# Causal masking of the row-maximum scores moved from TensorE to VectorE, with the SBUF layout shifted to match

A Trainium2 kernel in raw Bass, reviewed for correctness before it was run.

## The reference

~~~python
import numpy as np
import jax
import jax.numpy as jnp
def _softmax(x, axis=-1):
    return jax.nn.softmax(x, axis=axis)
def _gelu(x):
    return jax.nn.gelu(x, approximate=True)
def _silu(x):
    return jax.nn.silu(x)
def _sigmoid(x):
    return jax.nn.sigmoid(x)
def _layernorm(x, axis=-1, eps=1e-05):
    m = jnp.mean(x, axis=axis, keepdims=True)
    v = jnp.var(x, axis=axis, keepdims=True)
    return (x - m) / jnp.sqrt(v + eps)
def _scatter_add(tgt, idx, src, axis=0):
    return tgt.at[idx].add(src)
def _segment_sum(src, seg, n):
    return jax.ops.segment_sum(src, seg, n)
kernel_name = 'mk_recurrent_d1_jaxref_r4_6f8e87'
def setup_inputs(seed: int=0):
    np.random.seed(seed)
    _w = jnp.asarray
    def _L0_attn_setup():
        import jax, jax.numpy as jnp
        import numpy as np
        B, N, H = (1, 1024, 512)
        NH, HD = (16, H // 16)
        WINDOW = 1024
        EPS = 1e-06
        THETA = 10000.0
        NEG = -1e+30
        def rmsnorm(x, w):
            var = jnp.mean(jnp.square(x.astype(jnp.float32)), axis=-1, keepdims=True)
            return (x * jax.lax.rsqrt(var + EPS)).astype(w.dtype) * w
        def rotate_half(x):
            x1, x2 = (x[..., :x.shape[-1] // 2], x[..., x.shape[-1] // 2:])
            return jnp.concatenate((-x2, x1), axis=-1)
        key = jax.random.key(seed)
        k1, k2, k3 = jax.random.split(key, 3)
        x = jax.random.normal(k1, (B, N, H), dtype=jnp.float32)
        w_qkv = jax.random.normal(k2, (H, 3 * H), dtype=jnp.float32) * (1.0 / np.sqrt(H))
        w_out = jax.random.normal(k3, (H, H), dtype=jnp.float32) * (1.0 / np.sqrt(H))
        q_gamma = jnp.ones((HD,), dtype=jnp.float32)
        k_gamma = jnp.ones((HD,), dtype=jnp.float32)
        return {'x': x, 'w_qkv': w_qkv, 'w_out': w_out, 'q_gamma': q_gamma, 'k_gamma': k_gamma}
    _L0_attn_in = _L0_attn_setup()
    def _L0_ffn_setup():
        import jax, jax.numpy as jnp
        import numpy as np
        DIM = 512
        HID = 1408
        ZERO_POINT = 128.0
        def _qlinear(x, wq, scale):
            W = (wq.astype(jnp.float32) - ZERO_POINT) * scale[:, None]
            return jnp.einsum('bsd,hd->bsh', x, W)
        key = jax.random.key(seed)
        ks = jax.random.split(key, 7)
        B, S = (4, 512)
        sg = jax.random.uniform(ks[1], (HID,)) * (0.02 / np.sqrt(DIM)) + 0.0001
        su = jax.random.uniform(ks[3], (HID,)) * (0.02 / np.sqrt(DIM)) + 0.0001
        sd = jax.random.uniform(ks[5], (DIM,)) * (0.02 / np.sqrt(HID)) + 0.0001
        return {'x': jax.random.normal(ks[0], (B, S, DIM), dtype=jnp.float32), 'wq_gate': jax.random.randint(ks[2], (HID, DIM), 0, 64, dtype=jnp.int32), 's_gate': sg, 'wq_up': jax.random.randint(ks[4], (HID, DIM), 0, 64, dtype=jnp.int32), 's_up': su, 'wq_down': jax.random.randint(ks[6], (DIM, HID), 0, 64, dtype=jnp.int32), 's_down': sd}
    _L0_ffn_in = _L0_ffn_setup()
    _d = {'L0_attn_x': _L0_attn_in['x'], 'L0_attn_w_qkv': _L0_attn_in['w_qkv'], 'L0_attn_w_out': _L0_attn_in['w_out'], 'L0_attn_q_gamma': _L0_attn_in['q_gamma'], 'L0_attn_k_gamma': _L0_attn_in['k_gamma'], 'L0_ffn_wq_gate': _L0_ffn_in['wq_gate'], 'L0_ffn_s_gate': _L0_ffn_in['s_gate'], 'L0_ffn_wq_up': _L0_ffn_in['wq_up'], 'L0_ffn_s_up': _L0_ffn_in['s_up'], 'L0_ffn_wq_down': _L0_ffn_in['wq_down'], 'L0_ffn_s_down': _L0_ffn_in['s_down']}
    _x0 = _d['L0_attn_x']
    _d['L0_attn_x'] = jax.random.normal(jax.random.fold_in(jax.random.key(seed), 1), (4, 512, 512), dtype=_x0.dtype)
    del _x0
    return _d
def reference(L0_attn_x, L0_attn_w_qkv, L0_attn_w_out, L0_attn_q_gamma, L0_attn_k_gamma, L0_ffn_wq_gate, L0_ffn_s_gate, L0_ffn_wq_up, L0_ffn_s_up, L0_ffn_wq_down, L0_ffn_s_down):
    def _L0_attn_ref(x, w_qkv, w_out, q_gamma, k_gamma):
        import jax, jax.numpy as jnp
        import numpy as np
        B, N, H = (1, 1024, 512)
        NH, HD = (16, H // 16)
        WINDOW = 1024
        EPS = 1e-06
        THETA = 10000.0
        NEG = -1e+30
        def rmsnorm(x, w):
            var = jnp.mean(jnp.square(x.astype(jnp.float32)), axis=-1, keepdims=True)
            return (x * jax.lax.rsqrt(var + EPS)).astype(w.dtype) * w
        def rotate_half(x):
            x1, x2 = (x[..., :x.shape[-1] // 2], x[..., x.shape[-1] // 2:])
            return jnp.concatenate((-x2, x1), axis=-1)
        b, n, _ = x.shape
        qkv = jnp.einsum('bnh,hm->bnm', x, w_qkv)
        q, k, v = jnp.split(qkv, 3, axis=-1)
        q = q.reshape(b, n, NH, HD).transpose(0, 2, 1, 3)
        k = k.reshape(b, n, NH, HD).transpose(0, 2, 1, 3)
        v = v.reshape(b, n, NH, HD).transpose(0, 2, 1, 3)
        q = rmsnorm(q, q_gamma)
        k = rmsnorm(k, k_gamma)
        inv_freq = 1.0 / THETA ** (jnp.arange(0, HD, 2, dtype=jnp.float32) / HD)
        t = jnp.arange(n, dtype=jnp.float32)
        freqs = t[:, None] * inv_freq[None, :]
        emb = jnp.concatenate((freqs, freqs), axis=-1)
        cos = jnp.cos(emb)[None, None, :, :]
        sin = jnp.sin(emb)[None, None, :, :]
        q = q * cos + rotate_half(q) * sin
        k = k * cos + rotate_half(k) * sin
        kv_len = k.shape[-2]
        q_idx = jnp.arange(n)[:, None] + (kv_len - n)
        k_idx = jnp.arange(kv_len)[None, :]
        mask = (q_idx >= k_idx) & (q_idx - k_idx <= WINDOW)
        scores = jnp.einsum('bhqd,bhkd->bhqk', q, k) / np.sqrt(HD)
        scores = jnp.where(mask[None, None, :, :], scores, NEG)
        attn = jax.nn.softmax(scores, axis=-1)
        out = jnp.einsum('bhqk,bhkd->bhqd', attn, v)
        out = out.transpose(0, 2, 1, 3).reshape(b, n, H)
        return jnp.einsum('bnh,hm->bnm', out, w_out)
    def _L0_ffn_ref(x, wq_gate, s_gate, wq_up, s_up, wq_down, s_down):
        import jax, jax.numpy as jnp
        import numpy as np
        DIM = 512
        HID = 1408
        ZERO_POINT = 128.0
        def _qlinear(x, wq, scale):
            W = (wq.astype(jnp.float32) - ZERO_POINT) * scale[:, None]
            return jnp.einsum('bsd,hd->bsh', x, W)
        gate = _qlinear(x, wq_gate, s_gate)
        gate = jax.nn.silu(gate)
        up = _qlinear(x, wq_up, s_up)
        return _qlinear(gate * up, wq_down, s_down)
    x = L0_attn_x
    xn = _layernorm(x, axis=-1)
    s = _L0_attn_ref(xn, L0_attn_w_qkv, L0_attn_w_out, L0_attn_q_gamma, L0_attn_k_gamma)
    g = _silu(_L0_ffn_ref(xn, L0_ffn_wq_gate, L0_ffn_s_gate, L0_ffn_wq_up, L0_ffn_s_up, L0_ffn_wq_down, L0_ffn_s_down))
    x = x + s * g
    return x
_drawn_inputs = setup_inputs
def setup_inputs(seed=0):
    import zlib
    import numpy as np
    out = dict(_drawn_inputs(seed))
    spreads = {'L0_attn_q_gamma': (1.0, 0.6), 'L0_attn_k_gamma': (1.0, 0.6)}
    factors = {'L0_attn_w_qkv': 8.0,
     'L0_attn_w_out': 8.0,
     'L0_ffn_s_gate': 8.0,
     'L0_ffn_s_up': 8.0,
     'L0_ffn_s_down': 8.0}
    for name, (base, spread) in spreads.items():
        noise = np.random.default_rng([zlib.crc32(name.encode()), seed]).standard_normal(out[name].shape)
        drawn = base * np.exp(spread * noise) if base else spread * noise
        out[name] = jnp.asarray(drawn.astype(out[name].dtype))
    for name, factor in factors.items():
        out[name] = (out[name] * factor).astype(out[name].dtype)
    return out
~~~

## The kernel before

This version passed the check below.

Parts that the change does not touch are left out, as marked.

~~~python
from contextlib import ExitStack
import numpy as np
import concourse.bass as bass
from concourse import mybir
ALU = mybir.AluOpType
ACT = mybir.ActivationFunctionType
AX = mybir.AxisListType
F32 = mybir.dt.float32
F32R = mybir.dt.float32r
BF16 = mybir.dt.bfloat16
I32 = mybir.dt.int32
B, N, H = 4, 512, 512
NH = 16
HD = H // NH
P = 128
TB = N // P
KT = H // P
G = 4
HG = NH // G
GC = HG * HD
HID = 1408
MT = HID // P
LN_EPS, RMS_EPS, THETA, NEG, ZERO = 1e-5, 1e-6, 10000.0, -1e30, 128.0
SCALE = 1.0 / float(np.sqrt(HD))
VW = 2 * HD + 1
KS = 3 * HD
VR = 4
ST_OPS = [[(0, 0, 512)], [(1, 0, 384), (3, 384, 128)], [(2, 0, 256)]]
TURN = ()
SM_OPS = [[(0, 1, 2, 3)], [(0, 1), (2, 3)], [(0,), (1,), (2,), (3,)], [(0,), (1,), TURN, (2,), (3,)]]
SM_BASE = [sum(len(o) for o in SM_OPS[:t]) for t in range(TB)]
SM_UNIT = sum(len(o) for o in SM_OPS)
NOP = len(ST_OPS)
ST_W = [sum(o[2] for o in ops) for ops in ST_OPS]
ST_AT = [sum(ST_W[:e]) for e in range(NOP)]
UO = HG * NOP
RING = 4
AT_CG, AT_QST, AT_MX = 129152 // 4, 146016 // 4, 195424 // 4
HELD_B = AT_CG - 65536 // 4 - MT * N
HELD_C = AT_QST - AT_CG - 6 * H
HELD_D = AT_MX - AT_QST - 2 * MT * N
HALVES = 2 * MT
FIRST, PER_BEAT = -3, (2, 2, 2, 2, 2, 2, 2, 2, 1, 2, 1, 2)
CHUNKS = ((0, 1, 2), (3, 4, 5), (6, 7, 8), (9, 10))
def wait(eng, sem, value):
    if isinstance(value, int) and value <= 0:
        return
    eng.wait_ge(sem, value)
def wait_slot(eng, sem, n, pos, ring=2):
    value = n - pos if pos < ring - 1 else n - ring + 1
    if isinstance(value, int) and value <= 0:
        return
    eng.wait_ge(sem, value)
def build(nc, x, w_qkv, w_out, q_gamma, k_gamma, w_gu, s_gate, s_up, w_down, s_down,
          cos_tab, sin_tab, ident, ident_b, mask_s, mask_t, s_dram, rd_dram, wg_dram, hf_dram, out):
    top = ExitStack()
    with top:
        def sem(name):
            return top.enter_context(nc.semaphore(name))
        def tiles(stack):
            def sb(name, shape, dt=F32):
                return stack.enter_context(nc.sbuf_tensor(name, shape, dt))
            return sb
        psum = [top.enter_context(nc.psum_tensor(f"bank{n}", [P, 512], F32)) for n in range(8)]
        QKV_PS, GU_PS, X_PS, W_PS, ST_PS, PV_PS = psum[0], psum[1], psum[2:4], psum[4], psum[5:7], psum[7]
        DN_PS = psum[0:4]
        pa = ExitStack()
        sb = tiles(pa)
        wq_h = sb("wq_h", [P, KT, G * 3 * GC], F32R)
        wq_l = sb("wq_l", [P, KT, G * 3 * GC], F32R)
        wo_h = sb("wo_h", [P, KT, H], F32R)
        wo_l = sb("wo_l", [P, KT, H], F32R)
        xnt_h = sb("xnt_h", [P, KT, N], F32R)
        xnt_l = sb("xnt_l", [P, KT, N], F32R)
        xr = sb("xr", [P, TB, H])
        with ExitStack() as early:
            stage = tiles(early)("stage", [P, KT, G * 3 * GC + H])
        on_h = sb("on_h", [P, G, N], F32R)
        on_l = sb("on_l", [P, G, N], F32R)
        oh = sb("oh", [P, N])
        ol = sb("ol", [P, N])
        rdb = sb("rdb", [P, N])
        on = sb("on", [P, N])
        oraw = sb("oraw", [VW, HG, N])
        s_sb = sb("s_sb", [P, 2, H])
        den16 = sb("den16", [P, HG * TB])
        rd16 = sb("rd16", [P, HG * TB])
        idf = sb("idf", [P, P])
        idr = sb("idr", [P, P], F32R)
        idb = sb("idb", [P, P], BF16)
        msk_s = sb("msk_s", [P, P], BF16)
        msk_t = sb("msk_t", [P, P], BF16)
        gam = sb("gam", [P, 2, HD])
        cg = sb("cg", [P, TB, 2, HD])
        sg = sb("sg", [P, TB, 2, HD])
        half = sb("half", [P, 8])
        st6 = sb("st6", [P, 2, 8])
        mv = sb("mv", [P, 2, 8])
        ve = sb("ve", [P, 2, 8])
        rstd = sb("rstd", [P, 2, 8])
        sq = sb("sq", [P, 2, 2 * HG, HD + 1])
        ss = sb("ss", [P, 2, 8])
        rr = sb("rr", [P, 2, 8])
        qn = sb("qn", [P, 2, 2, HG, HD])
        ra = sb("ra", [P, 1, 2, HG, HD])
        rb = sb("rb", [P, 1, 2, HG, HD])
        ctab, stab = rb[:, 0, 0], rb[:, 0, 1]
        qp = sb("qp", [P, 2, 2 * GC])
        tt = sb("tt", [P, 2, HG, 6, HD], F32R)
        qst = sb("qst", [P, 2, HG, N], F32R)
        kst = sb("kst", [P, 2, HG, N], F32R)
        va = sb("va", [P, VR, TB, HG, VW], F32R)
        mx = sb("mx", [P, HG * TB])
        mrow0 = sb("mrow0", [TB, P], F32R)
        mrow = sb("mrow", [(HG - 1) * TB, P], F32R)
        pf = sb("pf", [P, sum(ST_W)])
        ph = sb("ph", [P, sum(ST_W)], F32R)
        pl = sb("pl", [P, sum(ST_W)], F32R)
        wgu = sb("wgu", [P, RING, KT, P], F32R)
        g2 = sb("g2", [P, 2, N])
        sgu = sb("sgu", [P, 2, MT])
        hsc = sb("hsc", [P, 2, MT])
        sdb = sb("sdb", [P, H])
        pa.close()
        tl = ExitStack()
        sb = tiles(tl)
        wd = sb("wd", [P, MT, H], F32R)
        ht_h0 = sb("ht_h0", [P, MT, N], F32R)
        held_a = sb("held_a", [P, 2 * KT * G * 3 * GC - 2 * MT * N + 2 * KT * H])
        ht_l0 = sb("ht_l0", [P, MT, N], F32R)
        held_b = sb("held_b", [P, HELD_B])
        yt = sb("yt", [P, 2, H])
        gt = sb("gt", [P, 2, H])
        res = sb("res", [P, 2, H])
        held_c = sb("held_c", [P, HELD_C])
        ht_h1 = sb("ht_h1", [P, MT, N], F32R)
        ht_l1 = sb("ht_l1", [P, MT, N], F32R)
        held_d = sb("held_d", [P, HELD_D])
        xs = sb("xs", [P, TB, 2, H])
        tl.close()
        tr = ExitStack()
        sb = tiles(tr)
        wd_raw = sb("wd_raw", [P, MT, H], I32)
        held_f = sb("held_f", [P, 65536 // 4 - MT * H])
        hf_raw0 = sb("hf_raw0", [P, MT, N])
        held_g = sb("held_g", [P, AT_QST - 65536 // 4])
        hf_raw1 = sb("hf_raw1", [P, MT, N])
        tr.close()
        ht_h, ht_l, hf_raw = (ht_h0, ht_h1), (ht_l0, ht_l1), (hf_raw0, hf_raw1)
        id_in, c_in = sem("id_in"), sem("c_in")
        w_in = [sem(f"w_in{g}") for g in range(G + 1)]
        w_hi, w_lo = sem("w_hi"), sem("w_lo")
        idr_ok, ones_ok, tab_c, tab_ok = sem("idr_ok"), sem("ones_ok"), sem("tab_c"), sem("tab_ok")
        x_in = [sem(f"x_in{t}") for t in range(TB)]
        ln_s, ln_a, ln_v, ln_r = sem("ln_s"), sem("ln_a"), sem("ln_v"), sem("ln_r")
        xn_ok, xt_full, xt_hi, xt_lo = sem("xn_ok"), sem("xt_full"), sem("xt_hi"), sem("xt_lo")
        qkv_full, sq_ok, vh_ok, ss_ok, rr_ok = (sem(n) for n in ("qkv_full", "sq_ok", "vh_ok", "ss_ok", "rr_ok"))
        qn_ok, vl_ok, rope_ok, qp_ok = (sem(n) for n in ("qn_ok", "vl_ok", "rope_ok", "qp_ok"))
        th_ok, tl_ok, tq_full, tk_full = (sem(n) for n in ("th_ok", "tl_ok", "tq_full", "tk_full"))
        tq_ev, tk_ev = sem("tq_ev"), sem("tk_ev")
        sm_full, sm_ok, mt_full, mt_ok, m_in = (sem(n) for n in ("sm_full", "sm_ok", "mt_full", "mt_ok", "m_in"))
        m0_in = sem("m0_in")
        st_full, p_ok, pl_ok, pv_ok, o_ev = (sem(n) for n in ("st_full", "p_ok", "pl_ok", "pv_ok", "o_ev"))
# ... lines 164 to 180 left out
        LAST = B * G - 1
        SPLIT_AT = (-8, -6, -5, -4, -3)
        LOAD_AT, DOWN_AT = 57, 64
        def halves(c):
            b, rel = divmod(c - FIRST, 16)
            if rel >= len(PER_BEAT) or not 0 <= b < B:
                return []
            first = HALVES * b + sum(PER_BEAT[:rel])
# ... lines 189 to 191 left out
            return found[0] if found else None
        def there(index, count):
            return not isinstance(index, int) or 0 <= index < count
        SM_A, SM_B, SM_C = [(0,), (0,), (0,), (0, 1)], [(), (1,), (1,), (3,)], [(), (), (2, 3), (4,)]
        SM_T = [(), (), (), (2,)]
        NB = B * G * TB
        def at(c, first):
            d, t = divmod(c - first, 16)
            return (d, t) if t < TB else (0, None)
        def ln_at(r, c):
            if isinstance(r, int) and r == 0 and c < TB - 8:
                return 0, c + 8
            b, t = r + 1 + c // 16, c % 16 - 4
            t = t if 0 <= t < TB else None
            return (b, t) if there(b, B) else (b, None)
        def sm_count(r, c):
            return SM_UNIT * 4 * r + SM_UNIT * (c // 4) + SM_BASE[c % 4]
        def int_at(q):
            a = q % 2
            return pf[:, a * N:(a + 1) * N] if q < 6 else stage[:, 0, (2 + a) * N:(3 + a) * N]
        def early_m(c):
            n = c - LOAD_AT - 2
            return () if n < 0 else range(0, 3) if n == 0 else range(min(2 * n + 1, MT), min(2 * n + 3, MT))
        def load_x(eng, b, t):
            eng.dma_start(xr[:, t, :], x[b, t * P:(t + 1) * P, :]
                          if isinstance(b, int) else
                          x[bass.ds(b, 1), t * P:(t + 1) * P, :].rearrange("o p d -> (o p) d")
                          ).then_inc(x_in[t], 16)
        @block.sync
        def _(sp):
            def load_w(g):
                sp.dma_start(stage[:, :, g * 3 * GC:(g + 1) * 3 * GC],
                             w_qkv[:, :, g * 3 * GC:(g + 1) * 3 * GC]).then_inc(w_in[g], 16)
            load_x(sp, 0, 0)
            load_w(0)
            sp.dma_start(idf[:], ident).then_inc(id_in, 16)
            load_x(sp, 0, 1)
            for dst, src in ((ctab, cos_tab), (stab, sin_tab), (gam[:, 0, :], q_gamma.to_broadcast([P, HD])),
                             (gam[:, 1, :], k_gamma.to_broadcast([P, HD])), (idb[:], ident_b),
                             (msk_s[:], mask_s), (msk_t[:], mask_t)):
                sp.dma_start(dst, src).then_inc(c_in, 16)
            load_x(sp, 0, 2)
            load_w(1)
            load_x(sp, 0, 3)
            for g in range(2, G):
                load_w(g)
            sp.dma_start(stage[:, :, G * 3 * GC:], w_out).then_inc(w_in[G], 16)
            sp.dma_start(sgu[:, 0, :], s_gate).then_inc(sc_in, 16)
            sp.dma_start(sgu[:, 1, :], s_up).then_inc(sc_in, 16)
            sp.dma_start(sdb[:], s_down.to_broadcast([P, H])).then_inc(sd_in, 16)
            def int_load(q):
                wait(sp, wgc_ok, q - 1)
                if q == 6:
                    sp.wait_ge(w_lo, G + 1)
                sp.dma_start(int_at(q).bitcast(I32), w_gu[q]).then_inc(wi_in[q % 2], 16)
            def scratch_store(q):
                sp.wait_ge(wgc_ok, q + 1)
                sp.dma_start(wg_dram[q], wgu[:, q % RING].rearrange("p k n -> p (k n)").bitcast(F32)
                             ).then_inc(wg_out[q % RING], 16)
            def scratch_load(qq):
                s = qq % RING
                wait(sp, gu_full, qq - RING + 1)
                wait(sp, wg_out[s], 16 * len(range(s, HALVES, RING)))
                sp.dma_start(wgu[:, s].rearrange("p k n -> p (k n)").bitcast(F32), wg_dram[qq % HALVES]
                             ).then_inc(wg_in[s], 16)
            def next_load(qq):
                if qq is not None and HALVES <= qq + RING < HALVES * B:
                    scratch_load(qq + RING)
            def first_batch(qq):
                if qq is not None and qq < HALVES:
                    scratch_store(qq)
                    if qq + 2 < HALVES:
                        int_load(qq + 2)
            def hidden_store(qq):
                if qq is not None and qq % 2:
                    n = qq // 2
                    sp.wait_ge(hf_ok, n + 1)
                    sp.dma_start(hf_dram[n // MT, n % MT], g2[:, n % 2, :]).then_inc(hf_out[n % 2], 16)
            def load_wd(m):
                sp.dma_start(wd_raw[:, m, :], w_down[m]).then_inc(wd_in[m], 16)
            def load_hf(b, m):
                sp.dma_start(hf_raw[b % 2][:, m, :], hf_dram[b, m]).then_inc(hf_in[m], 16)
            for q in range(2):
                int_load(q)
# ... lines 276 to 284 left out
            def den_in(i):
                sp.wait_ge(rd_ok, i + 1)
                sp.dma_start(rd_dram[0:1, :].rearrange("o (p n) -> (o p) n", n=HG * TB),
                             rd16[:]).then_inc(rd_out, 16)
            def den_back(i):
                sp.wait_ge(rd_out, 16 * (i + 1))
                wait(sp, on_ok, i)
                sp.dma_start(rdb[:], rd_dram.rearrange("o (h n) -> (o h) n", h=HG).rearrange(
                    "h (o n) -> h o n", o=1).to_broadcast([HG, HD, N])).then_inc(rb_in, 16)
            def m0_out(r, c, par):
                wait(sp, sm_ok, sm_count(r, c) + 3)
                sp.dma_start(qst[KS:KS + 1, par, 0:1, :].bitcast(F32).rearrange(
                    "o h (t n) -> o (h t) n", t=TB), mrow0[:].bitcast(F32)).then_inc(m0_in, 16)
            def m_out(r, c, par):
                sp.wait_ge(mt_ok, 4 * r + c // 4 + 1)
                sp.dma_start(qst[KS:KS + 1, par, 1:HG, :].bitcast(F32).rearrange(
                    "o h (t n) -> o (h t) n", t=TB), mrow[:].bitcast(F32)).then_inc(m_in, 16)
            def s_store(b, t):
                sp.wait_ge(s_ev, 4 * b + t + 1)
                dst = s_dram[b, t * P:(t + 1) * P, :] if isinstance(b, int) else \
                    s_dram[bass.ds(b, 1), t * P:(t + 1) * P, :].rearrange("o p d -> (o p) d")
                sp.dma_start(dst, s_sb[:, t % 2, :]).then_inc(s_out[t % 2], 16)
            def beat(r, c):
# ... lines 308 to 346 left out
            def load_xs(b, t):
                rows = slice(t * P, (t + 1) * P)
                for a, src in ((0, x), (1, s_dram)):
                    v = src[b, rows, :] if isinstance(b, int) else \
                        src[bass.ds(b, 1), rows, :].rearrange("o p d -> (o p) d")
# ... lines 352 to 385 left out
        def _(pool):
            pool.memset(kst[KS:KS + 1, :, :, :].bitcast(F32), 1.0).then_inc(ones_ok, 1)
            pool.wait_ge(ones_ok, 1)
            pool.memset(half[:], -0.5).then_inc(ones_ok, 1)
# ... lines 390 to 392 left out
            def tables():
                pool.wait_ge(c_in, 16 * 7)
                for a in range(2):
                    for t in range(TB):
# ... lines 397 to 424 left out
            def out_sum(i):
                wait(pool, og_in, 16 * 2 * HG * (i + 1))
                wait(pool, onl_ok, i)
                pool.tensor_tensor(on[:], oh[:], ol[:], ALU.add).then_inc(os_ok, 1)
            def norm(i):
                pool.wait_ge(os_ok, i + 1)
# ... lines 431 to 451 left out
        def _(act):
# ... lines 453 to 475 left out
            def t_high(n, s):
# ... lines 477 to 480 left out
                act.activation(tt[:, s, :, 1:6:4, :], v, ACT.Copy).then_inc(th_ok, 1)
            def q_evac(n, par, t):
                if t == 0:
                    wait(act, st_full, NOP * (n - 5) + 1)
                act.wait_ge(tq_full, n + 1)
                act.activation(qst[0:KS, par, :, t * P:(t + 1) * P],
                               W_PS[0:KS, :].rearrange("p (h n) -> p h n", h=HG), ACT.Copy).then_inc(tq_ev, 1)
            def k_evac(n, par, t):
                act.wait_ge(tk_full, n + 1)
                act.activation(kst[0:KS, par, :, t * P:(t + 1) * P],
                               W_PS[0:KS, :].rearrange("p (h n) -> p h n", h=HG), ACT.Copy).then_inc(tk_ev, 1)
            def exps(j, c, e):
                w, tile = ST_W[e], slice(ST_AT[e], ST_AT[e] + ST_W[e])
                bank = ST_PS[(NOP * c + e) % 2]
                n = NOP * j + e
                act.wait_ge(st_full, n + 1)
                wait(act, pv_ok, n - NOP + 1)
                if n == 0:
                    act.wait_ge(wgc_ok, 6)
                act.activation(pf[:, tile], bank[:, 0:w], ACT.Exp, scale=SCALE)
                act.activation(ph[:, tile], bank[:, 0:w], ACT.Exp, scale=SCALE).then_inc(p_ok, 1)
            def o_evac(j, i, h):
                wait(act, pv_ok, NOP * (j + 1))
# ... lines 504 to 507 left out
            def o_high(i, g):
                act.wait_ge(on_ok, i + 1)
                act.activation(on_h[:, g, :], on[:], ACT.Copy).then_inc(onh_ok, 1)
            def m_evac(i, par):
                act.wait_ge(mt_full, i + 1)
                wait(act, m_in, 16 * i)
# ... lines 514 to 600 left out
        def _(dve):
# ... lines 602 to 610 left out
            def ln_stats(b, t):
# ... lines 612 to 618 left out
                dve.wait_ge(ln_a, n + 1)
                dve.tensor_scalar(ve[:, s, 0:1], mv[:, s, 1:2], LN_EPS, None, ALU.add).then_inc(ln_v, 1)
            def ln_apply(b, t):
                n = 4 * b + t
# ... lines 623 to 632 left out
            def squares(n, s):
                dve.wait_ge(sq_ok, n + 1)
                wait(dve, rr_ok, n - 1)
                dve.tensor_reduce(ss[:, s, :], sq[:, s], AX.X, ALU.add).then_inc(ss_ok, 1)
            def unit_rms(n, s, v, t):
                dve.wait_ge(rr_ok, n + 1)
                wait(dve, rope_ok, n - 1)
                dve.wait_ge(vh_ok, n + 1)
                dve.tensor_tensor(qn[:, s].rearrange("p a h d -> p (a h) d"),
                                  QKV_PS[:, 0:2 * GC].rearrange("p (h d) -> p h d", d=HD),
                                  rr[:, s, :].rearrange("p (h o) -> p h o", o=1).to_broadcast([P, 2 * HG, HD]),
                                  ALU.mult).then_inc(qn_ok, 1)
                dve.tensor_tensor(va[:, v, t, :, HD:2 * HD],
                                  QKV_PS[:, 2 * GC:3 * GC].rearrange("p (h d) -> p h d", d=HD),
                                  va[:, v, t, :, 0:HD].bitcast(F32), ALU.subtract).then_inc(vl_ok, 1)
            def rope_sum(n, s):
                dve.wait_ge(rope_ok, n + 1)
                wait(dve, tl_ok, n - 1)
                wait(dve, th_ok, n - 1)
                dve.tensor_tensor(qp[:, s, :], ra[:, 0].rearrange("p a h d -> p (a h d)"),
                                  rb[:, 0].rearrange("p a h d -> p (a h d)"), ALU.add).then_inc(qp_ok, 1)
            def t_low(n, s):
                dve.wait_ge(th_ok, n + 1)
                dve.tensor_tensor(tt[:, s, :, 2:5:2, :], qp[:, s, :].rearrange("p (a h d) -> p h a d", a=2, h=HG),
                                  tt[:, s, :, 0:4:3, :].bitcast(F32), ALU.subtract).then_inc(tl_ok, 1)
            def p_low(j, e):
                tile = slice(ST_AT[e], ST_AT[e] + ST_W[e])
                dve.wait_ge(p_ok, NOP * j + e + 1)
                dve.tensor_tensor(pl[:, tile], pf[:, tile], ph[:, tile].bitcast(F32),
                                  ALU.subtract).then_inc(pl_ok, 1)
            def maxima(r, c, ops):
                qb, w = c % 4, (c % 4 + 1) * P
                for o in ops:
                    if o >= len(SM_OPS[qb]):
                        continue
                    heads = SM_OPS[qb][o]
                    if qb == 0 and o == 0:
                        wait(dve, mt_full, 4 * r + c // 4)
                    wait(dve, sm_full, sm_count(r, c) + o + 1)
                    bank = X_PS[(sm_count(0, c) + o) % 2]
                    if heads == TURN:
                        wait(dve, m0_in, 16 * (4 * r + c // 4))
                        dve.tensor_scalar(mrow0[:], bank[0:TB, 0:P], -1.0, None, ALU.mult).then_inc(sm_ok, 1)
                        continue
                    h0 = heads[0]
                    dve.tensor_reduce(mx[:].rearrange("p (h t) -> p h t", t=TB)[:, h0:h0 + len(heads), qb],
                                      bank[:, 0:len(heads) * w].rearrange(
                                          "p (h n) -> p h n", n=w), AX.X, ALU.max).then_inc(sm_ok, 1)
            def recip(i):
                wait(dve, d_in, 16 * (i + 1))
                wait(dve, rd_out, 16 * i)
                dve.reciprocal(rd16[:], den16[:]).then_inc(rd_ok, 1)
            def o_low(i, g):
                dve.wait_ge(onh_ok, i + 1)
                dve.tensor_tensor(on_l[:, g, :], on[:], on_h[:, g, :].bitcast(F32),
                                  ALU.subtract).then_inc(onl_ok, 1)
            def gated(qq):
                if qq is None:
                    return
                n, m = qq // 2, qq // 2 % MT
                dve.wait_ge(gu_full, qq + 1)
                dve.wait_ge(th_gate, n + 1)
                if qq % 2 == 0:
                    dve.scalar_tensor_tensor(g2[:, n % 2, :], g2[:, n % 2, :], 1.0, GU_PS[:],
                                             ALU.add, ALU.mult).then_inc(ga_ok, 1)
                else:
                    wait(dve, sc_ok, 2)
                    dve.wait_ge(ga_ok, n + 1)
                    dve.scalar_tensor_tensor(g2[:, n % 2, :], GU_PS[:], hsc[:, 1, m:m + 1], g2[:, n % 2, :],
                                             ALU.mult, ALU.mult).then_inc(hf_ok, 1)
            def gu_weights(qq):
                if qq is None or qq >= HALVES:
                    return
                s = qq % RING
                dve.wait_ge(wi_in[qq % 2], 16 * (qq // 2 + 1))
                wait(dve, gu_full, qq - RING + 1)
                wait(dve, wg_out[s], 16 * (qq // RING))
                dve.tensor_scalar(wgu[:, s].rearrange("p k n -> p (k n)"), int_at(qq).bitcast(I32),
                                  -ZERO, None, ALU.add).then_inc(wgc_ok, 1)
            def wd_weights(m):
                dve.wait_ge(wd_in[m], 16)
                dve.tensor_scalar(wd[:, m, :], wd_raw[:, m, :], -ZERO, None, ALU.add).then_inc(wd_ok, 1)
            def low(h):
                b, m = divmod(h, MT)
                dve.wait_ge(hh_ok, h + 1)
                dve.tensor_tensor(ht_l[b % 2][:, m, :], hf_raw[b % 2][:, m, :],
                                  ht_h[b % 2][:, m, :].bitcast(F32), ALU.subtract).then_inc(hl_ok, 1)
# ... lines 720 to 776 left out
            def finish(b, t):
# ... lines 778 to 783 left out
                dve.wait_ge(sgx_ok, n + 1)
                dve.tensor_tensor(res[:, s, :], res[:, s, :], xs[:, t, 0, :], ALU.add).then_inc(res_ok, 1)
            dve.wait_ge(sd_in, 16)
            recip(LAST)
# ... lines 788 to 799 left out
        def _(pe):
# ... lines 801 to 809 left out
            def project(r, c, half_):
# ... lines 811 to 822 left out
                todo = [(x_, w_, k) for x_, w_ in ((xnt_h, wq_h), (xnt_l, wq_h), (xnt_h, wq_l)) for k in range(KT)]
                m = len(todo) // 2
                for a, (x_, w_, k) in list(enumerate(todo))[half_ * m:half_ * m + m]:
                    op = pe.matmul(QKV_PS[:, 0:3 * GC], x_[:, k, t * P:(t + 1) * P], w_[:, k, cols],
                                   start=(a == 0), stop=(a == len(todo) - 1))
                if half_:
                    op.then_inc(qkv_full, 1)
            def turn(r, c, a):
# ... lines 831 to 833 left out
                for h in range(HG):
                    op = pe.transpose(W_PS[0:KS, h * P:(h + 1) * P].bitcast(F32R),
                                      tt[:, s, h, 3 * a:3 * a + 3, :].rearrange("p c d -> p (c d)"), idr[:])
                op.then_inc((tq_full, tk_full)[a], 1)
            def scores_t(r, c, e):
                n, par, h = NOP * (16 * r + c) + e, c // 4 % 2, c % 4
                if h < 2 and e == 0:
                    wait(pe, m_in if h else m0_in, 16 * (4 * r + c // 4 + 1))
                wait(pe, p_ok, n - 1)
                bank = ST_PS[(NOP * c + e) % 2]
                for j, c0, w in ST_OPS[e]:
                    pe.matmul(bank[:, c0:c0 + w], kst[0:KS + 1, par, h, j * P:(j + 1) * P],
                              qst[0:KS + 1, par, h, j * P:N], start=True, stop=False)
                    op = pe.matmul(bank[:, c0:c0 + P], idb[:], msk_t[:], start=False, stop=True)
                op.then_inc(st_full, 1)
            def p_v(r, c, e):
                j_, v, h = 16 * r + c, c // 4 % VR, c % 4
                pe.wait_ge(pl_ok, NOP * j_ + e + 1)
                if e == 0:
                    wait(pe, o_ev, j_)
                    if h == 0:
                        wait(pe, vl_ok, j_ + 4)
                for j, c0, w in ST_OPS[e]:
                    a = ST_AT[e] + c0
                    for part in (ph, pl):
                        op = pe.matmul(PV_PS[0:VW, j * P:N], va[:, v, j, h, :], part[:, a:a + w],
                                       start=(j == 0 and part is ph), stop=(j == 2 and part is pl))
                op.then_inc(pv_ok, 1)
            def maxima(r, c, ops):
                n, par, qb, w = 16 * r + c, c // 4 % 2, c % 4, (c % 4 + 1) * P
                for o in ops:
                    if o >= len(SM_OPS[qb]):
                        continue
                    if o == 0:
                        pe.wait_ge(tq_ev, n + 1)
                        pe.wait_ge(tk_ev, n + 1)
                    wait(pe, sm_ok, sm_count(r, c) + o - 1)
                    bank = X_PS[(sm_count(0, c) + o) % 2]
                    if SM_OPS[qb][o] == TURN:
                        wait(pe, sm_ok, sm_count(r, c) + 1)
                        pe.transpose(bank[0:TB, 0:P], mx[:, 0:TB], idf[:]).then_inc(sm_full, 1)
                        continue
                    for a, h in enumerate(SM_OPS[qb][o]):
                        pe.matmul(bank[:, a * w:(a + 1) * w], qst[0:KS, par, h, qb * P:(qb + 1) * P],
                                  kst[0:KS, par, h, 0:w], start=True, stop=False)
                        op = pe.matmul(bank[:, (a + 1) * w - P:(a + 1) * w], idb[:], msk_s[:], start=False, stop=True)
                    op.then_inc(sm_full, 1)
            def max_turn(r, c):
                wait(pe, sm_ok, sm_count(r, c + 1))
                wait(pe, tk_ev, min(16 * r + c + 2, NB) if isinstance(r, int) else 16 * r + c + 2)
                pe.transpose(W_PS[0:(HG - 1) * TB, 0:P], mx[:, TB:], idf[:]).then_inc(mt_full, 1)
            def out_proj(b, t, part):
                if t == 0 and part != 1:
                    wait(pe, onl_ok if part else onh_ok, 4 * b + 4)
                todo = [(o_, w_, g) for o_, w_ in ((on_h, wo_h), (on_h, wo_l), (on_l, wo_h)) for g in range(G)]
                m = len(todo) // 3
                for a, (o_, w_, g) in list(enumerate(todo))[part * m:part * m + m]:
                    op = pe.matmul(W_PS[:], o_[:, g, t * P:(t + 1) * P], w_[:, g, :],
                                   start=(a == 0), stop=(a == len(todo) - 1))
                if part == 2:
                    op.then_inc(wo_full, 1)
            def gate_half(qq):
                if qq is None:
                    return
                b, q = divmod(qq, HALVES)
                s, n = qq % RING, qq // 2
                if q == 0:
                    wait(pe, xt_hi, 4 * b + 4)
                    wait(pe, xt_lo, 4 * b + 4)
                if b == 0:
                    pe.wait_ge(wgc_ok, q + 1)
                else:
                    wait(pe, wg_in[s], 16 * len([v for v in range(HALVES, qq + 1) if v % RING == s]))
                if q % 2:
                    pe.wait_ge(ga_ok, n + 1)
                else:
                    wait(pe, hf_ok, n)
                todo = [(x_, k) for x_ in (xnt_h, xnt_l) for k in range(KT)]
                for a, (x_, k) in enumerate(todo):
                    op = pe.matmul(GU_PS[:], wgu[:, s, k, :], x_[:, k, :],
                                   start=(a == 0), stop=(a == len(todo) - 1))
                op.then_inc(gu_full, 1)
            def down(b, t):
                n = 4 * b + t
                wait(pe, y_ok, n - 3)
                if n == 0:
                    wait(pe, vl_ok, NB)
                    wait(pe, hf_ok, MT * B)
                    wait(pe, sm_ok, SM_UNIT * B * G)
                    wait(pe, wd_ok, MT)
                for m in range(MT):
# ... lines 925 to 930 left out
            def beat(r, c):
# ... lines 932 to 934 left out
                if isinstance(r, int) and r == 0 and c == -4:
                    pe.wait_ge(c_in, 16 * 7)
                    pe.wait_ge(ones_ok, 4)
                attend, mxs, proj = there(j, NB), there(j + 4, NB), there(j + 7, NB)
# ... lines 939 to 1016 left out
                if b == 1:
                    if t == 0:
                        wait(pe, tk_ev, NB)
                        wait(pe, mt_ok, B * G)
                    wait(pe, s_ev, 4 * (B - 1) + t)
                    for part in range(3):
                        out_proj(B - 1, t, part)
def kernel(L0_attn_x, L0_attn_w_qkv, L0_attn_w_out, L0_attn_q_gamma, L0_attn_k_gamma,
           L0_ffn_wq_gate, L0_ffn_s_gate, L0_ffn_wq_up, L0_ffn_s_up, L0_ffn_wq_down, L0_ffn_s_down):
    import ml_dtypes
    import concourse.bacc as bacc
    from concourse.bass_utils import run_bass_kernel_spmd
    def ar(a):
        return np.asarray(a)
    inv = (1.0 / np.float32(THETA) ** (np.arange(0, HD, 2, dtype=np.float32) / np.float32(HD))).astype(np.float32)
    ang = np.arange(N, dtype=np.float32)[:, None] * inv[None, :]
    ang = np.concatenate([ang, ang], -1)
    sign = np.where(np.arange(HD) < HD // 2, -1.0, 1.0)
    root = np.sqrt(float(HD))
    cos_tab = (np.cos(ang.astype(np.float64)) * root).astype(np.float32)
    sin_tab = (np.sin(ang.astype(np.float64)) * sign * root).astype(np.float32)
    tri = np.arange(P)
    arrays = {
        "x": np.ascontiguousarray(ar(L0_attn_x)),
        "w_qkv": np.ascontiguousarray(ar(L0_attn_w_qkv).reshape(KT, P, 3, G, GC).transpose(1, 0, 3, 2, 4)
                                      .reshape(P, KT, G * 3 * GC)),
        "w_out": np.ascontiguousarray(ar(L0_attn_w_out).reshape(KT, P, H).transpose(1, 0, 2)),
        "q_gamma": ar(L0_attn_q_gamma).reshape(1, HD),
        "k_gamma": ar(L0_attn_k_gamma).reshape(1, HD),
        "w_gu": np.ascontiguousarray(np.stack([ar(w).reshape(MT, P, KT, P).transpose(0, 3, 2, 1)
                                               for w in (L0_ffn_wq_gate, L0_ffn_wq_up)], 1).reshape(HALVES, P, KT * P)),
        "s_gate": np.ascontiguousarray(ar(L0_ffn_s_gate).reshape(MT, P).T),
        "s_up": np.ascontiguousarray(ar(L0_ffn_s_up).reshape(MT, P).T),
        "w_down": np.ascontiguousarray(ar(L0_ffn_wq_down).T.reshape(MT, P, H)),
        "s_down": ar(L0_ffn_s_down).reshape(1, H),
        "cos_tab": np.ascontiguousarray(cos_tab.reshape(TB, P, HD).transpose(1, 0, 2)),
        "sin_tab": np.ascontiguousarray(sin_tab.reshape(TB, P, HD).transpose(1, 0, 2)),
        "ident": np.eye(P, dtype=np.float32),
        "ident_b": np.eye(P, dtype=np.float32).astype(ml_dtypes.bfloat16),
        "mask_s": np.where(tri[None, :] > tri[:, None], NEG, 0.0).astype(ml_dtypes.bfloat16),
        "mask_t": np.where(tri[:, None] > tri[None, :], NEG, 0.0).astype(ml_dtypes.bfloat16),
    }
    nc = bacc.Bacc("TRN2", target_bir_lowering=False, num_devices=1, dynamic_dma_scratch_size=1024)
    d = {k: nc.dram_tensor(k, a.shape, mybir.dt.from_np(a.dtype), kind="ExternalInput").ap()
         for k, a in arrays.items()}
    s_dram = nc.dram_tensor("s_dram", (B, N, H), F32, kind="Internal").ap()
    rd_dram = nc.dram_tensor("rd_dram", (1, HG * N), F32, kind="Internal").ap()
    wg_dram = nc.dram_tensor("wg_dram", (HALVES, P, KT * P), F32, kind="Internal").ap()
    hf_dram = nc.dram_tensor("hf_dram", (B, MT, P, N), F32, kind="Internal").ap()
    out = nc.dram_tensor("out", (B, N, H), F32, kind="ExternalOutput").ap()
    build(nc, d["x"], d["w_qkv"], d["w_out"], d["q_gamma"], d["k_gamma"], d["w_gu"], d["s_gate"],
          d["s_up"], d["w_down"], d["s_down"], d["cos_tab"], d["sin_tab"], d["ident"], d["ident_b"],
          d["mask_s"], d["mask_t"], s_dram, rd_dram, wg_dram, hf_dram, out)
    r = run_bass_kernel_spmd(nc, [arrays], core_ids=[0])
    return r.results[0]["out"]
~~~

## The change

The row-maximum pass no longer adds the causal mask with an extra identity matmul in each score group. VectorE now adds a bf16 mask to the raw scores and takes the maximum along the row in one `tensor_tensor_reduce` per head, with the result going into the head's column of `mx`. A mask of N columns, zero except for the triangular last block, serves every query block through the slice `msk_w[:, N - w:N]`. The old 128-column mask is removed, the overlay offsets move down by its 256 bytes, and the new mask and a scratch output go at the end of SBUF.

~~~diff
--- before.py
+++ after.py
@@ -34,9 +34,9 @@
 ST_W = [sum(o[2] for o in ops) for ops in ST_OPS]
 ST_AT = [sum(ST_W[:e]) for e in range(NOP)]
 UO = HG * NOP
 RING = 4
-AT_CG, AT_QST, AT_MX = 129152 // 4, 146016 // 4, 195424 // 4
+AT_CG, AT_QST, AT_MX = 128896 // 4, 145760 // 4, 195168 // 4
 HELD_B = AT_CG - 65536 // 4 - MT * N
 HELD_C = AT_QST - AT_CG - 6 * H
 HELD_D = AT_MX - AT_QST - 2 * MT * N
 HALVES = 2 * MT
@@ -51,9 +51,9 @@
     if isinstance(value, int) and value <= 0:
         return
     eng.wait_ge(sem, value)
 def build(nc, x, w_qkv, w_out, q_gamma, k_gamma, w_gu, s_gate, s_up, w_down, s_down,
-          cos_tab, sin_tab, ident, ident_b, mask_s, mask_t, s_dram, rd_dram, wg_dram, hf_dram, out):
+          cos_tab, sin_tab, ident, ident_b, mask_w, mask_t, s_dram, rd_dram, wg_dram, hf_dram, out):
     top = ExitStack()
     with top:
         def sem(name):
             return top.enter_context(nc.semaphore(name))
@@ -87,9 +87,8 @@
         rd16 = sb("rd16", [P, HG * TB])
         idf = sb("idf", [P, P])
         idr = sb("idr", [P, P], F32R)
         idb = sb("idb", [P, P], BF16)
-        msk_s = sb("msk_s", [P, P], BF16)
         msk_t = sb("msk_t", [P, P], BF16)
         gam = sb("gam", [P, 2, HD])
         cg = sb("cg", [P, TB, 2, HD])
         sg = sb("sg", [P, TB, 2, HD])
@@ -120,8 +119,10 @@
         g2 = sb("g2", [P, 2, N])
         sgu = sb("sgu", [P, 2, MT])
         hsc = sb("hsc", [P, 2, MT])
         sdb = sb("sdb", [P, H])
+        msk_w = sb("msk_w", [P, N], BF16)
+        seen = sb("seen", [P, N], BF16)
         pa.close()
         tl = ExitStack()
         sb = tiles(tl)
         wd = sb("wd", [P, MT, H], F32R)
@@ -227,9 +228,9 @@
             sp.dma_start(idf[:], ident).then_inc(id_in, 16)
             load_x(sp, 0, 1)
             for dst, src in ((ctab, cos_tab), (stab, sin_tab), (gam[:, 0, :], q_gamma.to_broadcast([P, HD])),
                              (gam[:, 1, :], k_gamma.to_broadcast([P, HD])), (idb[:], ident_b),
-                             (msk_s[:], mask_s), (msk_t[:], mask_t)):
+                             (msk_w[:], mask_w), (msk_t[:], mask_t)):
                 sp.dma_start(dst, src).then_inc(c_in, 16)
             load_x(sp, 0, 2)
             load_w(1)
             load_x(sp, 0, 3)
@@ -673,12 +674,16 @@
                     if heads == TURN:
                         wait(dve, m0_in, 16 * (4 * r + c // 4))
                         dve.tensor_scalar(mrow0[:], bank[0:TB, 0:P], -1.0, None, ALU.mult).then_inc(sm_ok, 1)
                         continue
-                    h0 = heads[0]
-                    dve.tensor_reduce(mx[:].rearrange("p (h t) -> p h t", t=TB)[:, h0:h0 + len(heads), qb],
-                                      bank[:, 0:len(heads) * w].rearrange(
-                                          "p (h n) -> p h n", n=w), AX.X, ALU.max).then_inc(sm_ok, 1)
+                    if qb == 0 and o == 0:
+                        dve.wait_ge(c_in, 16 * 7)
+                    for a, h in enumerate(heads):
+                        col = h * TB + qb
+                        op = dve.tensor_tensor_reduce(
+                            seen[:, 0:w], bank[:, a * w:(a + 1) * w], msk_w[:, N - w:N], 1.0, -3.0e38,
+                            ALU.add, ALU.max, mx[:, col:col + 1])
+                    op.then_inc(sm_ok, 1)
             def recip(i):
                 wait(dve, d_in, 16 * (i + 1))
                 wait(dve, rd_out, 16 * i)
                 dve.reciprocal(rd16[:], den16[:]).then_inc(rd_ok, 1)
@@ -873,11 +878,10 @@
                         wait(pe, sm_ok, sm_count(r, c) + 1)
                         pe.transpose(bank[0:TB, 0:P], mx[:, 0:TB], idf[:]).then_inc(sm_full, 1)
                         continue
                     for a, h in enumerate(SM_OPS[qb][o]):
-                        pe.matmul(bank[:, a * w:(a + 1) * w], qst[0:KS, par, h, qb * P:(qb + 1) * P],
-                                  kst[0:KS, par, h, 0:w], start=True, stop=False)
-                        op = pe.matmul(bank[:, (a + 1) * w - P:(a + 1) * w], idb[:], msk_s[:], start=False, stop=True)
+                        op = pe.matmul(bank[:, a * w:(a + 1) * w], qst[0:KS, par, h, qb * P:(qb + 1) * P],
+                                       kst[0:KS, par, h, 0:w], start=True, stop=True)
                     op.then_inc(sm_full, 1)
             def max_turn(r, c):
                 wait(pe, sm_ok, sm_count(r, c + 1))
                 wait(pe, tk_ev, min(16 * r + c + 2, NB) if isinstance(r, int) else 16 * r + c + 2)
@@ -1052,9 +1056,10 @@
         "cos_tab": np.ascontiguousarray(cos_tab.reshape(TB, P, HD).transpose(1, 0, 2)),
         "sin_tab": np.ascontiguousarray(sin_tab.reshape(TB, P, HD).transpose(1, 0, 2)),
         "ident": np.eye(P, dtype=np.float32),
         "ident_b": np.eye(P, dtype=np.float32).astype(ml_dtypes.bfloat16),
-        "mask_s": np.where(tri[None, :] > tri[:, None], NEG, 0.0).astype(ml_dtypes.bfloat16),
+        "mask_w": np.concatenate([np.zeros((P, N - P)), np.where(tri[None, :] > tri[:, None], NEG, 0.0)],
+                                 1).astype(ml_dtypes.bfloat16),
         "mask_t": np.where(tri[:, None] > tri[None, :], NEG, 0.0).astype(ml_dtypes.bfloat16),
     }
     nc = bacc.Bacc("TRN2", target_bir_lowering=False, num_devices=1, dynamic_dma_scratch_size=1024)
     d = {k: nc.dram_tensor(k, a.shape, mybir.dt.from_np(a.dtype), kind="ExternalInput").ap()
@@ -1065,7 +1070,7 @@
     hf_dram = nc.dram_tensor("hf_dram", (B, MT, P, N), F32, kind="Internal").ap()
     out = nc.dram_tensor("out", (B, N, H), F32, kind="ExternalOutput").ap()
     build(nc, d["x"], d["w_qkv"], d["w_out"], d["q_gamma"], d["k_gamma"], d["w_gu"], d["s_gate"],
           d["s_up"], d["w_down"], d["s_down"], d["cos_tab"], d["sin_tab"], d["ident"], d["ident_b"],
-          d["mask_s"], d["mask_t"], s_dram, rd_dram, wg_dram, hf_dram, out)
+          d["mask_w"], d["mask_t"], s_dram, rd_dram, wg_dram, hf_dram, out)
     r = run_bass_kernel_spmd(nc, [arrays], core_ids=[0])
     return r.results[0]["out"]
~~~

## The check

The check is the build for the chip, then a run in the instruction-level simulator with its race detector on. The run must end, and the outputs must be finite and agree with the reference within bounds. The ways it can end:

A. it passes
B. a data race: two accesses to the same memory (SBUF, PSUM or DRAM) that nothing orders, a PSUM bank conflict among them
C. a semaphore race: a wait that different increments can meet, or an increment or clear that is not ordered with a wait and can change what the wait sees
D. deadlock or hang: instructions wait on each other for ever, whether the build finds the cycle, the simulator stops, or the run times out
E. NaN or inf turns up in an output or on the way
F. wrong values: finite, but they differ from the reference by more than the check allows
G. a read of memory that was never written or still holds another tile's data, or an access out of bounds
H. the build refuses the kernel: no space, an operand or instruction that the hardware rules do not allow, or a check of the builder such as low-precision accumulation
I. the chip stops the program with an error

## The review, before the run

**Least trusted place: `seen`.** Every new reduction writes `seen[:, 0:w]`, and nothing reads it.
- Inside `for a, h in enumerate(heads)`, up to four VectorE instructions write the same bytes with no wait between them.
- Across ops, PE waits for `sm_count(r, c) + o - 1`. That puts op o-2 before op o, but not op o-1.
- So this is a same-engine write-after-write ordered only by VectorE's in-order queue. The Trainium skill (VectorE: DVE Perf Modes) reports a hazard for a same-engine read after write; here no read exists.
- The earlier version already relies on in-order completion. `exps` increments `p_ok` only on the `ph` activation, yet `p_low` reads both `pf` and `ph`. Consecutive `sm_ok` increments were likewise separated only by queue order.
- A detector that demands a semaphore for every same-engine overlap would still report this one.

**SBUF space.** The sum from `wq_h` gives:
- `cg` at 128896, `qst` at 145760 and `mx` at 195168, which are exactly the new constants.
- `pl` ends at 211616, `wgu` at 219808 and `g2` at 223904.
- With `sgu` and `hsc` padded to 96 bytes each, `sdb` ends at 226144, `msk_w` at 227168 and `seen` at 228192.
- The partition less the DMA scratch is 229376 - 1024 = 228352, which leaves about 160 bytes for anything else the builder reserves. It fits unless the builder reserves more than that.

**Overlays.** `held_b`, `held_c` and `held_d` follow the constants.
- `ht_l0` plus `held_b` ends at 128896.
- `ht_l1` ends at 190816, and `held_d` fills to 195168.
- `xs` ends at 211552, inside `pl`, so it never reaches `msk_w`.
- The tiles from `cg` to `sdb` all move by the same 256 bytes, and the tail tiles over them move with them. The tail waits therefore still cover the same pairs.

**Mask load.** Seven transfers increment `c_in` by 16. `dve.wait_ge(c_in, 16 * 7)` needs all of them and stands before the first read, at `qb == 0 and o == 0`. PE had already waited for the same count. SP issues these loads near the start with no wait in front of them, so no cycle appears.

**Mask geometry.** The output rows are queries, from the stationary `qst`, and the columns are keys. For w of 128, 256, 384 or 512, `msk_w[:, N - w:N]` has w columns and its last 128 hold key > query. This matches the removed matmul on columns `(a + 1) * w - P` to `(a + 1) * w`.

**PSUM.** Each head's matmul is now a complete group with `start=True, stop=True`. A later head's start clears bits in the bank but not data, and no head accumulates afterwards. `sm_full` still follows the last matmul. `sm_ok` follows the last reduction, so both `X_PS` banks are released after all reads.

**Semaphore counts.** `op.then_inc(sm_ok, 1)` fires once per op, as before, and the TURN branch is unchanged. `sm_count` and all its waits still agree.

**`mx`.** `col = h * TB + qb` is the element that the old strided view wrote. The wait on `mt_full` at the start of a group still protects the previous transposes. The columns that each transpose needs are written before it.

**Operands.** One input is in PSUM and one in SBUF, both starting at partition 0, and the accumulator output is fp32 [P, 1]. The positional order is taken as output, inputs, scale, initial value, two operators, accumulator. The builder's signature is not shown, and a refusal over it or over the bf16 output is possible.

**Numerics.** -1e30 plus a score stays finite in bf16, and the initial -3.0e38 is finite in fp32. Even a bf16-rounded maximum would only move the softmax shift. The denominator uses the same shifted exponentials, so the ratio holds.

**Uninitialised reads.** `seen` is never read, and `msk_w` is filled completely. `idb` and `msk_t` are still loaded and used by `scores_t`.

Chances: A 56%, B 22%, C 2%, D 2%, E 2%, F 3%, G 1%, H 11%, I 1%.

Forecast: A

## The result

The version failed with a data race.

~~~text
RaceCondition: Single-core race (core 0)
WRITE(seen) without proper synchronization with prior op WRITE(seen) which is DVE instruction #39, but this WRITE is only synchronized with DVE instructions through #34.
Prior Instruction I-3940 : DVE TENSOR_TENSOR_REDUCE_ADD_MAX wait:S[c_in]>=112 out=[dt.bfloat16@seen_set:[[512, 128], [1, 128]], dt.float32@mx_set:[[16, 128], [1, 1]]] in=[dt.float32@bank2_set:[[512, 128], [1, 128]], dt.bfloat16@msk_w_set+384:[[512, 128], [1, 128]], -300000000000000000000000000000000000000, 1] isa_opcode=174 verify=True op_name=TENSOR_TENSOR_REDUCE_ADD_MAX rd1_en=True subdim=0 shape=CustomDveShape.TTSS imm2=0.0 row=1 perf_max=0 stateful=False 
Current Instruction I-3941 : DVE TENSOR_TENSOR_REDUCE_ADD_MAX out=[dt.bfloat16@seen_set:[[512, 128], [1, 128]], dt.float32@mx_set+4:[[16, 128], [1, 1]]] in=[dt.float32@bank2_set+128:[[512, 128], [1, 128]], dt.bfloat16@msk_w_set+384:[[512, 128], [1, 128]], -300000000000000000000000000000000000000, 1] isa_opcode=174 verify=True op_name=TENSOR_TENSOR_REDUCE_ADD_MAX rd1_en=True subdim=0 shape=CustomDveShape.TTSS imm2=0.0 row=1 perf_max=0 stateful=False 
~~~

## The repair

A later version passed the same check. Against the failing version:

~~~diff
--- before.py
+++ after.py
@@ -115,19 +115,18 @@
         pf = sb("pf", [P, sum(ST_W)])
         ph = sb("ph", [P, sum(ST_W)], F32R)
         pl = sb("pl", [P, sum(ST_W)], F32R)
         wgu = sb("wgu", [P, RING, KT, P], F32R)
         g2 = sb("g2", [P, 2, N])
         sgu = sb("sgu", [P, 2, MT])
         hsc = sb("hsc", [P, 2, MT])
         sdb = sb("sdb", [P, H])
         msk_w = sb("msk_w", [P, N], BF16)
-        seen = sb("seen", [P, N], BF16)
         pa.close()
         tl = ExitStack()
         sb = tiles(tl)
         wd = sb("wd", [P, MT, H], F32R)
         ht_h0 = sb("ht_h0", [P, MT, N], F32R)
         held_a = sb("held_a", [P, 2 * KT * G * 3 * GC - 2 * MT * N + 2 * KT * H])
         ht_l0 = sb("ht_l0", [P, MT, N], F32R)
         held_b = sb("held_b", [P, HELD_B])
         yt = sb("yt", [P, 2, H])
@@ -674,19 +673,19 @@
                     if heads == TURN:
                         wait(dve, m0_in, 16 * (4 * r + c // 4))
                         dve.tensor_scalar(mrow0[:], bank[0:TB, 0:P], -1.0, None, ALU.mult).then_inc(sm_ok, 1)
                         continue
                     if qb == 0 and o == 0:
                         dve.wait_ge(c_in, 16 * 7)
                     for a, h in enumerate(heads):
                         col = h * TB + qb
                         op = dve.tensor_tensor_reduce(
-                            seen[:, 0:w], bank[:, a * w:(a + 1) * w], msk_w[:, N - w:N], 1.0, -3.0e38,
+                            bank[:, a * w:(a + 1) * w], bank[:, a * w:(a + 1) * w], msk_w[:, N - w:N], 1.0, -3.0e38,
                             ALU.add, ALU.max, mx[:, col:col + 1])
                     op.then_inc(sm_ok, 1)
             def recip(i):
                 wait(dve, d_in, 16 * (i + 1))
                 wait(dve, rd_out, 16 * i)
                 dve.reciprocal(rd16[:], den16[:]).then_inc(rd_ok, 1)
             def o_low(i, g):
                 dve.wait_ge(onh_ok, i + 1)
                 dve.tensor_tensor(on_l[:, g, :], on[:], on_h[:, g, :].bitcast(F32),
~~~

## Which parts matter

Each of these was run through the same check:

- only the part of the repair at lines 683 to 683 (from `seen[:, 0:w], bank[:, a * w:(a + 1) * w], msk_w[:, N - w:N], 1.0, -3.0`) of the failing version: passed the check

## Why

The fault is the scratch output in `dve.tensor_tensor_reduce`. Each trip of `for a, h in enumerate(heads)` names `seen[:, 0:w]` as the full-width output, and the `[P, 1]` maximum goes to `mx[:, col:col + 1]`. The trips of one op therefore all write the same bytes from column 0. Only the last one carries an increment, through `op.then_inc(sm_ok, 1)`, and no wait stands between them.

The message can be read back into the code. The prior instruction carries `wait:S[c_in]>=112`, which is 16 * 7. In VectorE's `maxima` that wait is issued only under `if qb == 0 and o == 0`, so this is the first head of a group's first op.

For that op, `SM_OPS[0][0]` is `(0, 1, 2, 3)` and w is 128.
- Trip a = 0 has h = 0. It reads `bank2` from its start and `msk_w` from 512 - 128 = 384, and it writes `mx` column 0 and `seen` columns 0 to 127.
- Trip a = 1 has h = 1. It reads `bank2` from 128 and the same mask slice, and it writes `mx` column 1 * 4 + 0 = 4 and again `seen` columns 0 to 127.

These are the printed operands, `bank2_set+128` and `mx_set+4`.

The earlier instruction is number 39 on VectorE. The later one is ordered only through number 34, the last VectorE completion it is known to follow. The detector does not take program order on VectorE as ordering for two writes to the same bytes, so it reports write after write on `seen`.

The version before had no such pair. One `tensor_reduce` handled all heads of an op and wrote only `mx`.

In the repair, line 683 decides, and applied alone it passed. It makes the full-width output `bank[:, a * w:(a + 1) * w]`, the slice that the instruction itself reads.
- Within one op the heads now write disjoint columns.
- Across ops, the same `X_PS` bank returns two ops later. In `maxima`, PE writes that bank only after `wait(pe, sm_ok, sm_count(r, c) + o - 1)`, which covers op o-2, and VectorE writes there again only after the new op's `sm_full`. That chain orders the reuse.
- The masked scores left in the bank are not needed afterwards. The next op in that bank writes the columns that are then read, by matmuls with `start=True` or, for `TURN`, by a transpose.
- The bank is fp32, so the PSUM output has a 4-byte dtype.

This is a cure in the checker's own terms, because the overlapping unordered writes no longer exist. Nothing is merely hidden from the check. Deleting the declaration of `seen` only frees its SBUF space. With line 683 changed, `seen` has no user.

The new offsets, the mask shape, the `c_in` wait and the simplified matmul groups were all in the version that passed, so none of them caused this failure.

The evidence leaves two points open. The run stopped at the first pair, so whether heads of consecutive ops would also have been reported is not shown. What instruction 34 was is not shown either. Keeping `seen` and giving each head of an op its own slice or a wait is not run.

## On a chip

The code shown gives no way for it to harm the result on a chip: nothing reads `seen`, and the values that matter go to different `mx` columns. On that ground only the checker objects; the Trainium skill page on VectorE measures a same-engine read-after-write hazard, and no instruction reads `seen`. No chip run is shown.

## The review in hindsight

The review named the exact cause, ranked it as the place that deserves the least trust and gave B 22%, but chose A. The step that went wrong is "The earlier version already relies on in-order completion", with `exps` and `p_ok` as the example.

That precedent shows something else. There a consumer on another engine waits on a later instruction's semaphore, and the wait is taken to cover the earlier instruction as well. The two activations write `pf` and `ph`, which are different tiles, so no same-engine overlap was tested. Consecutive `sm_ok` increments concern counts, and no shared bytes.

The code did hold a closer precedent. In `gated`, the even and the odd call for one n write the same `g2` slice, and the second waits on `dve.wait_ge(ga_ok, n + 1)`, an increment from VectorE's own earlier instruction. The second also reads the slice, so this wait serves a read after write too and does not single out write after write. `p_low` reuses its slice of `pl` through a chain over other engines: `pl_ok`, `pv_ok`, `p_ok`. Seeing these orderings and none between the heads was a reason to move weight to B.

The review's checks of the mask geometry, `c_in`, `mx` and the matmul groups in PSUM were borne out by the repair, which left those parts alone and passed.

## What to carry to other kernels

When one instruction is split into several on the same engine, check every output of the new instructions, including a mandatory output that nothing reads. In this check, two VectorE writes to the same bytes with no wait or explicit drain between them that covers the first are a race, even if the data is dead. Two remedies to consider are separate bytes for each instruction, with their later reuse checked as well, and a write in place over an operand, as the repair did with the PSUM bank. For a write in place, check that nothing needs the operand afterwards, that the output covers exactly the elements read, that its dtype is allowed there, and that the next writer of those bytes waits. A semaphore on a later instruction that covers earlier ones for another engine is no evidence that the engine's own overlapping writes are ordered.
